# A change to a kernel

A Trainium2 kernel in raw Bass. Each change is traced through the code before it is run; then its result is given, and at the end why.

## The inputs

From the reference program:

~~~python
kernel_name = 'mk_adaln_attn_ffn_d1_seqx_r4_091a1c'
~~~

The reference program's inputs, by name, type and shape:

~~~text
x: float32 [32, 64, 1024]
itok_B_8_3872: int32 [32]
itok_B_0_15: int32 [32]
L0_cond_log_dt: float32 [64]
L0_cond_C: float32 [64, 64, 2]
L0_cond_log_A_real: float32 [64, 64]
L0_cond_A_imag: float32 [64, 64]
L0_cond_D: float32 [64]
L0_attn_Wq: float32 [1024, 1024]
L0_attn_Wk: float32 [256, 1024]
L0_attn_Wv: float32 [256, 1024]
L0_attn_Wo: float32 [1024, 1024]
L0_cond2_weights: float32 [16, 64, 64]
L0_ffn_W_base: float32 [1024, 1024]
L0_ffn_gate_W: float32 [8, 1024]
L0_ffn_A: float32 [8, 8, 1024]
L0_ffn_B: float32 [8, 1024, 8]
~~~

## The kernel

This version passes the check below. Parts that the changes do not touch are left out, as marked.

~~~python
from contextlib import ExitStack
import concourse.bass as bass
import numpy as np
from concourse import mybir
F32 = mybir.dt.float32
F32R = mybir.dt.float32r
I32 = mybir.dt.int32
U32 = mybir.dt.uint32
ALU = mybir.AluOpType
ACT = mybir.ActivationFunctionType
AX_X = mybir.AxisListType.X
P = 128
NB, S, L = 32, 64, 1024
TOK = NB * S
NJ = L // P
NMODE = 64
HD, NKV, REP = 32, 8, 4
NG = NKV // 4
NQT = NG * REP
NPAIR = NB // 2
# ... lines 21 to 23 left out
JOINT = [(0, 256), (256, 676), (676, NBASE)]
NCOND = 16
SCALING = 2.0
HB = 32
# ... lines 28 to 40 left out
CONSTS = {}
def _layout(*fields):
    at = 0
    for name, n in fields:
        CONSTS[name] = (at, n)
        at += n
    return at
NCONST = _layout(("ident", P), ("cos", S), ("sin", S), ("causal", S), ("pos", NJ), ("step", HB),
                 ("off", 3), ("off_rad", 3), ("half_pi", 1), ("chan", 1), ("iota8", NE))
def constants():
    t = np.zeros((P, NCONST), np.float32)
    def put(name, v):
        at, n = CONSTS[name]
        t[:, at:at + n] = v
    p = np.arange(P)
    put("ident", np.eye(P))
    inv_freq = (1.0 / np.float32(10000.0) ** (np.arange(0, HD, 2, dtype=np.float32) / HD)).astype(np.float32)
    freqs = np.outer(np.arange(S, dtype=np.float32), inv_freq).astype(np.float32)
    emb = np.concatenate([freqs, freqs], axis=-1)
    put("cos", np.cos(emb.astype(np.float64)).T[p % HD])
    sign = np.where(p % HD < HD // 2, -1.0, 1.0)[:, None]
    put("sin", sign * np.sin(emb.astype(np.float64)).T[p % HD])
# ... lines 63 to 75 left out
    return ap.unsqueeze(1).to_broadcast([ap.shape[0], n, ap.shape[1]])
def along(ap, n):
    return ap.unsqueeze(2).to_broadcast([ap.shape[0], ap.shape[1], n])
def build(nc, x_conv, x_nat, lens, cond, modes, d_skip,
          w_qk, w_v, w_o, w_cond, w_ffn, w_b, consts, out):
    ctx = ExitStack()
    with ctx:
        def sb(name, shape, dt=F32, stack=ctx):
            return stack.enter_context(nc.sbuf_tensor(name, shape, dt))
        def signal(name):
            return ctx.enter_context(nc.semaphore(name))
        def signals(name, ring):
            return [signal(f"{name}{i}") for i in range(ring)]
# ... lines 89 to 95 stand in the diff
        def C(name):
            at, n = CONSTS[name]
            return cst[:, at:at + n]
        s12 = ExitStack()
        y = [sb(f"y_{n}", [P, NJ, NB, S], F32R, s12) for n in ("hi", "lo")]
        WR = 3
        wraw = sb("wraw", [P, WR, NJ * P], F32, s12)
        wsp = [sb(f"w12_{n}", [P, WR, NJ * P], F32R, s12) for n in ("hi", "lo")]
        s1 = ExitStack()
        TR = 3
        toep = sb("toep", [P, TR, L], F32, s1)
        XH, XR = 2, 4
        xc = sb("xc", [P, XR, XH, NJ * NB], F32, s1)
# ... lines 109 to 126 left out
        rc = sb("rc", [P, RR, 512], F32, s2)
        rf = sb("rf", [P, RR, 512], F32, s2)
        SR = 3
        stg = [sb(f"stg_{n}", [P, SR, 512], F32R, s2) for n in ("hi", "lo")]
        s2.close()
        s12.close()
        s3 = ExitStack()
        wo = [sb(f"wo_{n}", [P, NQT, L], F32R, s3) for n in ("hi", "lo")]
        WS3 = 4
        wstage3 = sb("wstage3", [P, WS3, L], F32, s3)
        ot = [sb(f"ot_{n}", [P, 2, NQT, 2, S], F32R, s3) for n in ("hi", "lo")]
        xr = sb("xr", [P, 3, L], F32, s3)
        def k_slot(n):
# ... lines 140 to 161 stand in the diff
        xf_late = sb("xf_1", [P, 2, NJ, P], F32R, s4)
        WB_EARLY = 6
        wb_late = [sb(f"wb_{t}", [P, 2, NBASE], F32R, s4) for t in range(WB_EARLY, NJ)]
        NH = NE * RANK
        bexp_hi = sb("bexp_hi", [2 * NH, L], F32R, s4)
        bexp_lo = sb("bexp_lo", [2 * NH, L], F32R, s4)
        bexp_raw = sb("bexp_raw", [2 * NH, L], F32, s4)
        gt = sb("gt", [P, 8, NE], F32, s4)
        gi = sb("gi", [P, NE], U32, s4)
        gs = sb("gs", [P, 8], F32, s4)
        hw = sb("hw", [P, 2, NH], F32, s4)
        ht = sb("ht", [2 * NH, P], F32R, s4)
        late = 2 * L + 2 * NJ * P + 2 * (NJ - WB_EARLY) * NBASE + 3 * L + 10 * NE + 2 * NH + P
        sb("rest_of_wo", [P, 2 * NQT * L - late], F32, s4)
        WS4 = 3
        wstage4 = sb("wstage4", [P, WS4, NBASE], F32, s4)
        sb("ot_and_xr", [P, (WS3 * L + 4 * NQT * 2 * S + 3 * L) - WS4 * NBASE], F32, s4)
        x1 = [sb(f"x1_{n}", [P, L], F32, s4) for n in (0, 1)] + x1_late
        xf = [sb("xf_0", [P, 2, NJ, P], F32R, s4), xf_late]
        wb = [sb(f"wb_{t}", [P, 2, NBASE], F32R, s4) for t in range(WB_EARLY)] + wb_late
        s4.close()
        ld_cst, ld_prm, ld_len, ld_d = signal("ld_cst"), signal("ld_prm"), signal("ld_len"), signal("ld_d")
        ld_cond, ld_cmix = signal("ld_cond"), signal("ld_cmix")
        st_zero, st_k = signal("st_zero"), signals("st_k", 2)
        ld_toep, ld_xc = signals("ld_toep", TR), signals("ld_xc", XR)
# ... lines 187 to 193 stand in the diff
        a_set, v_set, v_rho, v_ang, v_cs = [signal(n) for n in (
            "a_set", "v_set", "v_rho", "v_ang", "v_cs")]
        g_zero, v_cidx, v_len, v_valid = [signal(n) for n in (
            "g_zero", "v_cidx", "v_len", "v_valid")]
        g_mag, a_mag, v_ph, v_round, a_sin, v_tab = [signal(n) for n in (
            "g_mag", "a_mag", "v_ph", "v_round", "a_sin", "v_tab")]
        pe_k, v_ke, v_k = [signal(n) for n in (
            "pe_k", "v_ke", "v_k")]
        pe_conv, v_mask, a_yhi, g_ylo = [signal(n) for n in (
# ... lines 203 to 225 stand in the diff
        PASSES = ((0, 0), (0, 1), (1, 0))
        names64 = ("dt", "ar", "rho", "rho32", "th", "k", "r", "vr", "v32", "e1", "tanh", "sh", "ch",
                   "cm1", "nr", "ni", "den", "t0", "t1", "t2", "gr", "gi", "cr", "ci")
        def M(name):
            return t64[:, names64.index(name), :]
        LOGDT, LOGA, AIM, CRE, CIM = (prm[:, i, :] for i in range(5))
        def load_parameters(sp):
            for half in (slice(0, NMODE), slice(NMODE, P)):
                sp.dma_start(prm[half, :, :], modes).then_inc(ld_prm, 16)
            sp.dma_start(cst[:], consts).then_inc(ld_cst, 16)
            sp.dma_start(d_row[:], d_skip.rearrange("(a h) -> a h", a=1)).then_inc(ld_d, 16)
            sp.dma_start(len_i[:], lens.partition_broadcast(P)).then_inc(ld_len, 16)
# ... lines 238 to 262 left out
        def exponents(gp, g):
            if 2 * g > 0:
                gp.wait_ge(v_tab, 2 * g)
            hs = slice(g * HGRP, (g + 1) * HGRP)
# ... lines 267 to 280 left out
        def phase_rates(v):
# ... lines 282 to 287 left out
            chain(v, v.tensor_scalar(M("k"), M("k"), ROUND, None, ALU.subtract))
# ... lines 289 to 293 left out
            chain(v, v.tensor_scalar(M("t1"), M("t0"), ROUND, None, ALU.subtract))
            v.scalar_tensor_tensor(M("v32"), M("vr"), float(HB), M("t1"), ALU.mult, ALU.subtract).then_inc(v_ang, 1)
            v.wait_ge(v_ang, 1)
        def phases(v, g):
            hs = slice(g * HGRP, (g + 1) * HGRP)
# ... lines 299 to 302 left out
            for i, part in enumerate((0, 0, 1)):
                v.tensor_scalar(rn[:, i, :], ph[:, part, :], C("off")[:, i:i + 1], ROUND, ALU.add, ALU.add).then_inc(v_ph, 1)
            v.wait_ge(v_ph, 5 * g + 5)
            for i, part in enumerate((0, 0, 1)):
                v.scalar_tensor_tensor(rn[:, i, :], rn[:, i, :], ROUND, ph[:, part, :],
                                                    ALU.subtract, ALU.subtract).then_inc(v_round, 1)
        def first_tables(v):
# ... lines 310 to 327 left out
            chain(v, v.tensor_tensor(M("gi"), M("t2"), M("k"), ALU.subtract))
# ... lines 329 to 334 left out
            v.tensor_tensor(M("cr"), M("t0"), M("t1"), ALU.subtract)
            chain(v, v.tensor_tensor(M("ci"), M("t2"), M("k"), ALU.add))
        def tables(v, g):
            hs = slice(g * HGRP, (g + 1) * HGRP)
# ... lines 339 to 342 left out
            chain(v, v.tensor_tensor(rn[:, 0, :], rn[:, 0, :], rn[:, 1, :], ALU.subtract))
# ... lines 344 to 348 left out
        def kernels_pe(pe, g):
# ... lines 350 to 352 left out
            for h in range(HGRP):
                cols = slice(h * HB, (h + 1) * HB)
                mm = pe.matmul(ps[0:HB, 4 + g % 2, cols], ltab[:, cols], rtab[:, cols], start=True, stop=True)
            mm.then_inc(pe_k, 1)
        def kernels_out(v, g):
# ... lines 358 to 360 left out
            v.tensor_copy(ksb[:, g % 2, :], ps[0:HB, 4 + g % 2, 0:GC]).then_inc(v_ke, 1)
# ... lines 362 to 372 left out
        def conv_loads(sp):
# ... lines 374 to 379 left out
            for h in range(S):
# ... lines 381 to 388 left out
                sp.dma_start(toep[:, h % TR, :], bass.AP(kpad, h * (KROW + 1), [[1, P], [1, L]])).then_inc(ld_toep[h % TR], 16)
# ... lines 390 to 392 left out
        def convolve(pe, h):
# ... lines 394 to 400 left out
            for d in range(NJ):
                mm = pe.matmul(ps[:, n % 4, i * 256 + d * NB:(i + 1) * 256], toep[:, h % TR, d * P:(d + 1) * P],
                               xc[:, (h // XH) % XR, h % XH, 0:(NJ - d) * NB], start=(d == 0), stop=(d == NJ - 1))
            mm.then_inc(pe_conv, 1)
# ... lines 405 to 410 left out
        def conv_masks(v):
# ... lines 412 to 420 left out
            for n in range(S // 2):
# ... lines 422 to 431 left out
                v.tensor_tensor(ym[:, n % 2, :, :], bank(n % 4).rearrange("p (i c) -> p i c", i=2),
# ... lines 433 to 435 left out
        def y_pair(part, n, i):
            return y[part][:, :, :, 2 * n + i]
        def ym_pair(n, i):
            return ym[:, n % 2, i, :].rearrange("p (j b) -> p j b", b=NB)
        def conv_hi(act):
# ... lines 441 to 444 left out
            for n in range(S // 2):
# ... lines 446 to 450 left out
                act.activation(y_pair(0, n, 0), ym_pair(n, 0), ACT.Copy)
                act.activation(y_pair(0, n, 1), ym_pair(n, 1), ACT.Copy).then_inc(a_yhi, 1)
        def conv_lo(gp):
# ... lines 454 to 456 left out
            for n in range(S // 2):
# ... lines 458 to 461 left out
                gp.tensor_tensor(y_pair(1, n, 0), ym_pair(n, 0), y_pair(0, n, 0).bitcast(F32), ALU.subtract)
                gp.tensor_tensor(y_pair(1, n, 1), ym_pair(n, 1), y_pair(0, n, 1).bitcast(F32), ALU.subtract).then_inc(g_ylo, 1)
        NU = NG + NQT
        def w_slot(m):
            return slice(0, 2) if m < 0 else slice((m + 2) % WR, (m + 2) % WR + 1)
# ... lines 467 to 478 left out
        def weight_hi(act, m):
            w_loaded(act, m)
            if w_users(m) > 0:
                act.wait_ge(pe_unit, w_users(m))
            act.activation(wsp[0][:, w_slot(m), :], wraw[:, w_slot(m), :], ACT.Copy).then_inc(a_whi, 1)
        def weight_lo(gp, m):
            gp.wait_ge(a_whi, m + 2)
            gp.tensor_tensor(wsp[1][:, w_slot(m), :], wraw[:, w_slot(m), :],
                                        wsp[0][:, w_slot(m), :].bitcast(F32), ALU.subtract).then_inc(g_wlo, 1)
        NVB = TOK // P // 2
        A, Z = NU - 2, NU - 1
        ORDER = [(m, g) for m in range(A) for g in range(4)] + \
                [(A, 0), (Z, 0), (A, 1), (A, 2), (A, 3), (Z, 1), (Z, 2), (Z, 3)]
        N_Z0, N_A3 = ORDER.index((Z, 0)), ORDER.index((A, 3))
        def next_weights(n):
            return Z if n == 4 * A - 2 else n // 4 + 1 if n % 4 == 0 and n // 4 + 1 < Z else None
        def qkv_transfers(sp):
# ... lines 496 to 506 stand in the diff
                    load_weights(sp, i // 4 + WR)
                if (m, g) == (NG + 1, 0):
                    for last in range(NVB + 4 * NG, NVB + 4 * NG + SR):
                        sp.wait_ge(st_stg[last % SR], 16 * 2 * (last // SR + 1))
                    load_kv(sp, 0)
                    load_kv(sp, 1)
                if (m, g) == (Z, 3):
                    sp.wait_ge(pe_unit, NU + 1)
                    load_q(sp, 1)
                    for t in range(WS3):
                        load_w3(sp, t)
                sp.wait_ge(a_rhi, i + 1)
                sp.wait_ge(v_rlo, i + 1)
                for part in range(2):
                    src = stg[part][:, n % SR, :]
                    if m < NG:
                        sp.dma_start(k_dram[part][m, :, g * 512:(g + 1) * 512], src.bitcast(F32)).then_inc(st_stg[n % SR], 16)
                    else:
                        sp.dma_start(q_dram[part][8 * g:8 * g + 8, :, m - NG, :].rearrange("b p s -> p b s"), src.rearrange("p (b s) -> p b s", s=S).bitcast(F32)).then_inc(st_stg[n % SR], 16)
                if (m, g) == (Z, 0):
                    for last in range(n - SR + 1, n + 1):
                        sp.wait_ge(st_stg[last % SR], 16 * 2 * (last // SR + 1))
                    sp.wait_ge(a_whi, NU + 1)
                    sp.wait_ge(g_wlo, NU + 1)
                    sp.wait_ge(pe_unit, NU - 1)
# ... lines 532 to 535 left out
            for t in range(WS3, NQT):
# ... lines 537 to 540 left out
            for n in range(NVB + 4 * NU - SR, NVB + 4 * NU):
                sp.wait_ge(st_stg[n % SR], 16 * 2 * (n // SR + 1))
        def qkv_matmuls(pe):
# ... lines 544 to 551 left out
            for n in range(NVB):
                for t in range(2):
                    tok = slice((2 * n + t) * P, (2 * n + t + 1) * P)
                    for j in range(NJ):
                        for a, b in PASSES:
                            mm = pe.matmul(ps[:, n, t * 256:(t + 1) * 256], yt[a][:, j, tok], wv[b][:, j, :],
                                           start=(j == 0 and a + b == 0), stop=(j == NJ - 1 and a == 1))
                mm.then_inc(pe_v, 1) if n < NVB - 1 else mm.then_inc(pe_unit, 1)
            for m, g in ORDER:
                if g == 0:
                    pe.wait_ge(a_whi, m + 2)
                    pe.wait_ge(g_wlo, m + 2)
                if (m, g) == (Z, 1):
# ... lines 565 to 571 stand in the diff
                for j in range(NJ):
                    for a, b in PASSES:
                        mm = pe.matmul(ps[:, 4 * (m % 2) + g, :], w[a][:, j, :], yt[b][:, j, g * 512:(g + 1) * 512],
                                       start=(j == 0 and a + b == 0), stop=(j == NJ - 1 and a == 1))
                mm.then_inc(pe_m, 1) if g < 3 else mm.then_inc(pe_unit, 1)
        def v_ready(eng, n):
            if n < NVB - 1:
                eng.wait_ge(pe_v, n + 1)
            else:
                eng.wait_ge(pe_unit, 1)
        def m_ready(eng, n):
            m, g = ORDER[n]
            if g < 3:
                if sum(other < 3 for _, other in ORDER[:n + 1]) > 0:
                    eng.wait_ge(pe_m, sum(other < 3 for _, other in ORDER[:n + 1]))
            else:
                eng.wait_ge(pe_unit, m + 2)
        def staging_free(eng, n):
            if n >= SR:
                eng.wait_ge(st_stg[(n - SR) % SR], 16 * 2 * ((n - SR) // SR + 1))
        def qkv_hi(act):
            act.wait_ge(g_ylo, S // 2)
# ... lines 594 to 600 stand in the diff
                act.wait_ge(g_rsum, n + 1)
                staging_free(act, NVB + n)
                act.activation(stg[0][:, (NVB + n) % SR, :], rf[:, n % RR, :], ACT.Copy).then_inc(a_rhi, 1)
                if n == N_Z0 + 1:
# ... lines 605 to 617 stand in the diff
                v.wait_ge(a_rhi, n + 1)
                v.tensor_tensor(stg[1][:, s, :], rf[:, n % RR, :], stg[0][:, s, :].bitcast(F32), ALU.subtract).then_inc(v_rlo, 1)
            for n in range(4 * NU):
                m, g = ORDER[n]
                m_ready(v, n)
                if n + 1 - RR > 0:
                    v.wait_ge(g_rsum, n + 1 - RR)
                acc = bank(4 * (m % 2) + g)
                v.stream_shuffle(rot[:, n % RR, :], acc, swap).then_inc(v_rot, 1)
                v.tensor_tensor(rc[:, n % RR, :].rearrange("p (b s) -> p b s", s=S),
                                            acc.rearrange("p (b s) -> p b s", s=S), across(C("cos"), 8), ALU.mult).then_inc(v_rcos, 1)
                if 1 <= n <= N_Z0:
                    rope_lo(n - 1)
                if n == N_A3 + 1:
                    sums(v, 0)
                if N_Z0 <= n < 4 * NU - 1:
                    rope_lo(n)
                if n == N_Z0:
                    v.wait_ge(a_whi, NU + 1)
                    v.wait_ge(g_wlo, NU + 1)
                    v.wait_ge(pe_unit, NU - 1)
                    v.memset(k_bd[0][:].bitcast(F32), 0.0).then_inc(v_zero3, 1)
                if n == N_A3:
                    scale_and_max(v, 0)
            scale_and_max(v, 1)
            rope_lo(4 * NU - 1)
        def qkv_rope_sin(gp):
            for n in range(4 * NU):
                if next_weights(n) is not None:
                    weight_lo(gp, next_weights(n))
                gp.wait_ge(v_rot, n + 1)
                r = rot[:, n % RR, :].rearrange("p (b s) -> p b s", s=S)
                gp.tensor_tensor(r, r, across(C("sin"), 8), ALU.mult).then_inc(g_rsin, 1)
                gp.wait_ge(g_rsin, n + 1)
                gp.wait_ge(v_rcos, n + 1)
                if n + 1 - RR > 0:
# ... lines 654 to 669 stand in the diff
        W4_TILES = {NUNIT: (0, 1, 2), NUNIT + 1: (3, 4, 5)}
        WO_TILES = {0: (0, 1), 1: (2, 3), 2: (4, 5, 6, 7)}
        WO_GP = (1, 3, 5)
        WO_AFTER_MAX, WO_AFTER_NORM = {2: (3,), 3: (5,)}, {1: (1,)}
        def wo_split(eng, t):
            eng.wait_ge(a_w3, t + 1)
            if sum(n not in WO_GP for n in range(t + 1)) > 0:
                eng.wait_ge(v_w3, sum(n not in WO_GP for n in range(t + 1)))
            if sum(n in WO_GP for n in range(t + 1)) > 0:
                eng.wait_ge(g_w3, sum(n in WO_GP for n in range(t + 1)))
        def wo_lo(eng, t):
            eng.wait_ge(a_w3, t + 1)
            ins = eng.tensor_tensor(wo[1][:, t, :], wstage3[:, t % WS3, :], wo[0][:, t, :].bitcast(F32), ALU.subtract)
            ins.then_inc(g_w3 if t in WO_GP else v_w3, 1)
# ... lines 684 to 696 stand in the diff
            for part in range(2):
                sp.dma_start(q_sb[i % 2][:, part, :, :, :].bitcast(F32), q_dram[part][2 * i:2 * i + 2].rearrange("b p t s -> p b t s")).then_inc(ld_q[i % 2], 16)
# ... lines 699 to 709 stand in the diff
                    act.wait_ge(pe_s, 2 * (i - 2) + 2)
            for part in range(2):
                for g in range(4):
# ... lines 713 to 731 stand in the diff
        def load_residual(sp, i):
            if i >= 3:
                sp.wait_ge(st_x1[(i - 3) % 3], 16 * ((i - 3) // 3 + 1))
            sp.dma_start(xr[:, i % 3, :], x_nat[i * P:(i + 1) * P, :]).then_inc(ld_x[i % 3], 16)
        def attention_transfers(sp):
            for i in range(NPAIR):
                if 1 <= i < NPAIR - 2:
                    load_q(sp, i + 2)
                if i + 3 < NPAIR:
                    load_kv(sp, i + 3)
                if i >= 1:
                    if i == NPAIR - 1:
# ... lines 744 to 749 left out
                    if i + 1 < NPAIR:
# ... lines 751 to 753 left out
            store_x1(sp, NPAIR - 1)
        def scores(pe, u):
            i, b = u // 2, u % 2
            pe.wait_ge(ld_q[i % 2], 16 * 2 * (i // 2 + 1))
            pe.wait_ge(a_kbd, 8 * (i + 1))
            if u > 0:
                pe.wait_ge(v_sc, u)
            pe.wait_ge(v_rcos, ORDER.index((A, 1)) + 1)
            for G in range(NG):
                for rp in range(2):
                    for a, c in PASSES:
                        mm = pe.matmul(ps[:, G, rp * 256:(rp + 1) * 256],
                                       q_sb[i % 2][:, a, b, G * REP + 2 * rp:G * REP + 2 * rp + 2, :],
                                       k_bd[i % 2][:, c, b, G, :], start=(a + c == 0), stop=(a == 1))
            mm.then_inc(pe_s, 1)
# ... lines 769 to 775 stand in the diff
                        at = G * 512 + rp * 256 + pair * P
                        mm = pe.transpose(ps[:, 2 + G, pair * 256 + rp * P:pair * 256 + (rp + 1) * P],
                                          sc[:, u % 2, at:at + P], C("ident"))
# ... lines 779 to 797 stand in the diff
                pe.wait_ge(a_othi, 2 * i + 2)
                pe.wait_ge(v_otlo, 2 * i + 2)
            if quarter % 2 == 0:
                if 2 * (i - 1) + n + 1 > 0:
                    pe.wait_ge(v_x1, 2 * (i - 1) + n + 1)
            for t in tiles:
                wo_split(pe, t)
                for a, c in PASSES:
                    mm = pe.matmul(ps[:, 6 + n, :], ot[a][:, i % 2, t, :, :], wo[c][:, t, n * 512:(n + 1) * 512],
                                   start=(t == 0 and a + c == 0), stop=(t == NQT - 1 and a == 1))
            mm.then_inc(pe_y, 1)
        def attention_matmuls(pe):
            scores(pe, 1)
            pe.wait_ge(v_rcos, 4 * NU)
            for w in HALF_SLOTS:
# ... lines 813 to 819 left out
                for part in (values, scores) if w < 2 else (scores, values):
                    u = w if part is values else w + 2
                    if u < NUNIT:
                        part(pe, u)
# ... lines 824 to 827 left out
        def scale_and_max(v, u):
            v.wait_ge(pe_s, u + 1)
            if u - 1 > 0:
                v.wait_ge(pe_t, u - 1)
            v.scalar_tensor_tensor(sc_groups(u), ps[:, 0:2, :].rearrange("p a (g k) -> p (a g) k", k=S),
# ... lines 833 to 835 left out
        def subtract_max(gp, u):
            gp.wait_ge(v_max, u + 1)
            gp.tensor_tensor(sc_groups(u), sc_groups(u), along(stat[:, u % 2, 0, :], S), ALU.subtract).then_inc(g_sub, 1)
# ... lines 839 to 843 left out
            v.tensor_reduce(stat[:, u % 2, 1, :], sc_groups(u), AX_X, ALU.add).then_inc(v_sum, 1)
            v.wait_ge(v_sum, u + 1)
            v.reciprocal(stat[:, u % 2, 2, :], stat[:, u % 2, 1, :]).then_inc(v_rec, 1)
        def normalise(gp, u):
            gp.wait_ge(v_rec, u + 1)
            gp.tensor_tensor(sc_groups(u), sc_groups(u), along(stat[:, u % 2, 2, :], S), ALU.mult).then_inc(g_prob, 1)
        def attention_softmax(v):
            for w in HALF_SLOTS:
                if w == 4:
                    v.wait_ge(ld_cond, 16)
                    for b in range(2):
                        r = slice(b * S, (b + 1) * S)
# ... lines 856 to 864 stand in the diff
                    i, n = (w - 1) // 2 - 1, (w - 1) % 2
                    v.wait_ge(pe_y, 4 * i + 2 * n + 2)
                    v.wait_ge(ld_x[i % 3], 16 * (i // 3 + 1))
                    x = xr[:, i % 3, n * 512:(n + 1) * 512]
                    v.tensor_tensor(x, bank(6 + n), x, ALU.add).then_inc(v_x1, 1)
                for t in W4_TILES.get(w, ()):
                    w4_lo(v, t)
                if w == NUNIT + 1:
                    xf_lo(v, 0)
                if w == 2:
                    wo_lo(v, 4)
                    wo_lo(v, 6)
                    wo_lo(v, 7)
                if w + 1 < NUNIT:
# ... lines 879 to 887 stand in the diff
                    scale_and_max(v, w + 2)
            i = NPAIR - 1
            v.wait_ge(pe_y, 4 * i + 4)
            x = xr[:, i % 3, 512:]
            v.tensor_tensor(x, bank(7), x, ALU.add).then_inc(v_x1, 1)
        def attention_scale(gp):
            for u in range(1, NUNIT):
                if u > 1:
                    subtract_max(gp, u)
                for t in WO_AFTER_MAX.get(u, ()):
                    wo_lo(gp, t)
                if u == 6:
                    zero_3(gp, mix)
                if 8 <= u < 8 + NPAIR:
                    gp.wait_ge(v_cidx, 2)
                    i = u - 8
                    gp.indirect_dma_start(craw[:, i, :], None, w_cond.rearrange("n c d -> (n c) d"),
                                          bass.IndirectOffsetOnAxis(ap=cidx[:, i:i + 1], axis=0))\
                      .then_inc(ld_cmix, 16)
                normalise(gp, u)
                for t in WO_AFTER_NORM.get(u, ()):
                    wo_lo(gp, t)
# ... lines 910 to 916 stand in the diff
                    act.wait_ge(v_rlo, 4 * NU)
                if 0 <= w < NUNIT:
# ... lines 919 to 940 stand in the diff
                if 0 <= w < NUNIT:
                    i = w // 2
# ... lines 943 to 954 stand in the diff
            if i >= 4:
                sp.wait_ge(st_out[(i - 4) % 4], 16 * ((i - 4) // 4 + 1))
            if i >= NPAIR - 3:
                sp.wait_ge(st_x1[i % 3], 16 * (i // 3 + 1))
            sp.dma_start(x1[i % 4][:], x1_dram[i * P:(i + 1) * P, :]).then_inc(ld_x1[i % 4], 16)
        def load_w4(sp, t):
            if t < WS4:
                wo_split(sp, NQT - 1)
            if t - WS4 + 1 > 0:
                sp.wait_ge(a_w4, t - WS4 + 1)
            if t - WS4 + 1 > 0:
                sp.wait_ge(v_w4, t - WS4 + 1)
            sp.dma_start(wstage4[:, t % WS4, :], w_ffn[:, t, :]).then_inc(ld_w4[t % WS4], 16)
        def ffn_transfers(sp):
            for t in range(WB_EARLY, WB_EARLY + 1):
                load_w4(sp, t)
            sp.wait_ge(pe_y, 4 * NPAIR)
# ... lines 972 to 975 left out
            for i in range(NPAIR + 1):
                if i + 2 < NPAIR:
                    load_x1(sp, i + 2)
                if 1 <= i < NPAIR:
# ... lines 980 to 982 left out
            for piece, (lo, hi) in enumerate(JOINT):
                sp.wait_ge(v_out, 3 * (NPAIR - 1) + piece + 1)
                cols = slice(max(lo - NPROJ, 0), hi - NPROJ)
                sp.dma_start(out[(NPAIR - 1) * P:, cols], x1[(NPAIR - 1) % 4][:, cols]).then_inc(st_last, 16)
            for i in range(NPAIR - 4, NPAIR - 1):
                sp.wait_ge(st_out[i % 4], 16 * (i // 4 + 1))
            sp.wait_ge(st_last, 16 * 3)
        def mix_channels(pe, i):
            pe.wait_ge(ld_x1[i % 4], 16 * (i // 4 + 1))
            pe.wait_ge(a_mix, 2)
            pe.wait_ge(v_sc, NUNIT)
            for half in range(2):
# ... lines 995 to 1001 left out
                for t in range(4):
                    at = (half * 4 + t) * P
                    mm = pe.matmul(ps[:, half, t * P:(t + 1) * P], x1[i % 4][:, at:at + P], mix[:, i, :],
                                   start=True, stop=True)
                mm.then_inc(pe_mix, 1)
        def joint_bank(i, piece):
            return ps[:, 2 + 3 * (i % 2) + piece, :]
        def own_experts(i):
            lo, hi = JOINT[0]
            return joint_bank(i, 0)[:, hi:hi + hi - NPROJ]
        def joint(pe, i, half):
            pe.wait_ge(a_xfhi, 2 * i + half + 1)
            pe.wait_ge(v_xflo, 2 * i + half + 1)
            if half == 0:
                if 3 * (i - 1) > 0:
                    pe.wait_ge(v_out, 3 * (i - 1))
                if i == 1:
                    pe.wait_ge(v_x1, 2 * NPAIR)
            tiles = range(half * 4, half * 4 + 4)
            if i == NPAIR - 1 and half == 1:
# ... lines 1022 to 1024 left out
            for t, pieces in order:
                pe.wait_ge(a_w4, t + 1)
                pe.wait_ge(v_w4, t + 1)
                for a, c in PASSES:
                    for piece in pieces:
                        lo, hi = JOINT[piece]
                        mm = pe.matmul(joint_bank(i, piece)[:, 0:hi - lo], xf[i % 2][:, a, t, :], wb[t][:, c, lo:hi],
                                       start=(t == 0 and a + c == 0), stop=(piece == 0 and t == NJ - 1 and a == 1))
                if t == NJ - 1 and pieces[0] == 0:
                    mm.then_inc(pe_f, 1)
        turned_h = ps[0:2 * NH, 1, 0:P]
        def turn_h(pe, i):
            pe.wait_ge(v_h, i + 1)
            pe.wait_ge(v_xflo, min(2 * (i + 2), 2 * NPAIR))
# ... lines 1039 to 1041 left out
        def experts(pe, i):
            pe.wait_ge(a_hthi, i + 1)
            pe.wait_ge(v_htlo, i + 1)
            for piece, (lo, hi) in enumerate(JOINT):
                col = slice(max(lo - NPROJ, 0), hi - NPROJ)
                dst = joint_bank(i, piece)[:, 0:hi - lo] if piece else own_experts(i)
                pe.matmul(dst, ht[:], bexp_hi[:, col], start=(piece == 0), stop=False)
                mm = pe.matmul(dst, ht[:], bexp_lo[:, col], start=False, stop=True)
                mm.then_inc(pe_out, 1)
        def ffn_matmuls(pe):
            for i in range(NPAIR + 1):
                if i < NPAIR:
# ... lines 1054 to 1056 left out
                if i + 1 < NPAIR:
# ... lines 1058 to 1062 left out
                if i < NPAIR:
                    joint(pe, i, 1)
        def xf_hi(act, i):
            if i - 1 > 0:
                act.wait_ge(pe_f, i - 1)
            for half in range(2):
                act.wait_ge(pe_mix, 2 * i + half + 1)
                act.activation(xf[i % 2][:, 0, half * 4:half * 4 + 4, :],
                                           bank(half).rearrange("p (t q) -> p t q", q=P), ACT.Copy).then_inc(a_xfhi, 1)
        def w4_hi(act, t):
            act.wait_ge(ld_w4[t % WS4], 16 * (t // WS4 + 1))
            act.activation(wb[t][:, 0, :], wstage4[:, t % WS4, :], ACT.Copy).then_inc(a_w4, 1)
        def w4_lo(v, t):
            v.wait_ge(a_w4, t + 1)
            v.tensor_tensor(wb[t][:, 1, :], wstage4[:, t % WS4, :], wb[t][:, 0, :].bitcast(F32),
                                      ALU.subtract).then_inc(v_w4, 1)
        def ffn_hi(act):
            act.wait_ge(pe_y, 4 * NPAIR)
# ... lines 1081 to 1083 left out
            act.activation(bexp_hi[:], bexp_raw[:], ACT.Copy).then_inc(a_p4, 1)
            for i in range(NPAIR + 1):
                if i >= 1:
# ... lines 1087 to 1093 left out
                    act.activation(ht[:], turned_h, ACT.Copy).then_inc(a_hthi, 1)
                if i + 1 < NPAIR:
                    xf_hi(act, i + 1)
        def ffn_expert_lo(gp):
            gp.wait_ge(a_p4, 1)
            gp.tensor_tensor(bexp_lo[:], bexp_raw[:], bexp_hi[:].bitcast(F32), ALU.subtract).then_inc(g_p4, 1)
# ... lines 1100 to 1134 left out
        def xf_lo(v, i):
            for half in range(2):
                v.wait_ge(a_xfhi, 2 * i + half + 1)
                dst, hi = (xf[i % 2][:, part, half * 4:half * 4 + 4, :] for part in (1, 0))
                v.tensor_tensor(dst, bank(half).rearrange("p (t q) -> p t q", q=P), hi.bitcast(F32),
                                            ALU.subtract).then_inc(v_xflo, 1)
        def ffn_gates(v):
            for t in range(WB_EARLY, NJ):
                w4_lo(v, t)
            for i in range(NPAIR + 1):
                if i >= 1:
                    gate(v, i - 1)
                    v.wait_ge(a_hthi, i)
                    v.tensor_tensor(ht[NH:, :], turned_h[NH:, :], ht[NH:, :].bitcast(F32), ALU.subtract).then_inc(v_htlo, 1)
                if i + 1 < NPAIR:
                    xf_lo(v, i + 1)
                if i >= 1:
                    v.wait_ge(v_base, i)
                    for piece, (lo, hi) in enumerate(JOINT):
                        v.wait_ge(pe_out, 3 * (i - 1) + piece + 1)
                        x = x1[(i - 1) % 4][:, max(lo - NPROJ, 0):hi - NPROJ]
                        total = joint_bank(i - 1, piece)[:, 0:hi - lo] if piece else own_experts(i - 1)
# ... lines 1157 to 1194 left out
def _layouts(i):
    def head_rows(w, heads):
        return w.reshape(-1, HD, L)[heads].reshape(-1, L)
# ... lines 1198 to 1200 left out
    q_heads = np.array([(4 * G + g) * REP + r for G in range(NG) for r in range(REP) for g in range(4)])
    wqk = np.concatenate([i["L0_attn_Wk"], head_rows(i["L0_attn_Wq"], q_heads)])
    wo = i["L0_attn_Wo"].reshape(L, -1, HD)[:, q_heads].reshape(L, NQT, P)
    ffn = np.concatenate([i["L0_ffn_gate_W"], i["L0_ffn_A"].reshape(NE * RANK, L), i["L0_ffn_W_base"]])
    return [
        x.reshape(NB, S, NJ, P)[..., ::-1].transpose(3, 1, 2, 0).reshape(P, S, NJ * NB),
        x.reshape(TOK, L),
# ... lines 1208 to 1211 left out
        wqk.reshape(NG + NQT, P, NJ, P).transpose(0, 3, 2, 1).reshape(NG + NQT, P, NJ * P),
# ... lines 1213 to 1219 left out
def kernel(**inputs):
# ... lines 1221 to 1224 left out
    for n, a in enumerate(_layouts({k: np.asarray(v) for k, v in inputs.items()})):
        a = np.ascontiguousarray(a)
        arrays[f"in_{n}_dram"] = a
        args.append(nc.dram_tensor(f"in_{n}_dram", a.shape, mybir.dt.from_np(a.dtype), kind="ExternalInput").ap())
    out = nc.dram_tensor("out_dram", (TOK, L), F32, kind="ExternalOutput").ap()
# ... lines 1230 to 1232 left out
~~~

## The check

Each version is built for the chip and then run in the instruction-level simulator with its race detector on. The run must end, and the outputs must be finite and agree with the reference within bounds. A version can fail by a data race, a semaphore race, a deadlock, NaN or inf, wrong values, a read of memory that it has not written, or a refusal by the build. The simulator fills memory that was never written with NaN and refuses most reads of bytes that still belong to an earlier tile.

## Change 1, to the kernel above

~~~diff
--- before.py
+++ after.py
@@ -89,7 +89,7 @@
         kpad = nc.dram_tensor("kpad", [S, KROW + 1], F32, kind="Internal")
         k_dram = [nc.dram_tensor(f"k_{n}", [NG, P, TOK], F32, kind="Internal").ap() for n in ("hi", "lo")]
         q_dram = [nc.dram_tensor(f"q_{n}", [NB, P, NQT, S], F32, kind="Internal").ap() for n in ("hi", "lo")]
-        v_dram = [nc.dram_tensor(f"v_{n}", [TOK, NKV * HD], F32, kind="Internal").ap() for n in ("hi", "lo")]
+        v_dram = nc.dram_tensor("v_rows", [TOK, NKV * HD], F32, kind="Internal").ap()
         x1_dram = nc.dram_tensor("x1_scratch", [TOK, L], F32, kind="Internal").ap()
         ps = ctx.enter_context(nc.psum_tensor("ps", [P, 8, 512], F32))
         cst = sb("cst", [P, NCONST])
@@ -140,22 +140,22 @@
             return sb(f"kbd_{n}", [P, 2, 2, NG, 4 * S], F32R, s3)
         def q_slot(n):
             return sb(f"q_{n}", [P, 2, 2, NQT, S], F32R, s3)
-        def v_slot(n):
-            return sb(f"vbd_{n}", [P, 2, 2, NG, 2, P], F32R, s3)
         k_1, q_1 = k_slot(1), q_slot(1)
         craw = sb("craw", [P, NPAIR, S], F32, s3)
         q_0, k_0 = q_slot(0), k_slot(0)
         sc = sb("sc", [P, 2, 1024], F32, s3)
-        v_0, v_1 = v_slot(0), v_slot(1)
-        q_sb, k_bd, v_bd = (q_0, q_1), (k_0, k_1), (v_0, v_1)
-        pt = [sb(f"pt_{n}", [P, 1024], F32R, s3) for n in ("hi", "lo")]
+        sb("rest_of_weights_and_rot", [P, 4096], F32, s3)
+        q_sb, k_bd = (q_0, q_1), (k_0, k_1)
+        pt = sb("pt", [P, 1024], F32, s3)
+        sb("rest_of_rf", [P, 1024], F32, s3)
         mix = sb("mix", [P, NPAIR, P], F32, s3)
         sb("rest_of_stg", [P, (2 * SR * 512) - NPAIR * P], F32, s3)
         stat = sb("stat", [P, 2, 3, 16], F32, s3)
         cidx_i = sb("cidx_i", [P, NB], I32, s3)
         cidx = sb("cidx", [P, NPAIR], U32, s3)
         kc = sb("kc", [P, 2, 2, NG, P], F32R, s3)
-        vc = sb("vc", [P, 2, 2, 2, NKV * HD], F32R, s3)
+        VR = 4
+        vc = sb("vc", [P, VR, 2, NKV * HD], F32, s3)
         s3.close()
         s4 = ExitStack()
         x1_late = [sb(f"x1_{n}", [P, L], F32, s4) for n in (2, 3)]
@@ -187,7 +187,7 @@
         ld_w = signals("ld_w", WR)
         st_stg = signals("st_stg", SR)
         ld_w3, ld_q, ld_k = signals("ld_w3", WS3), signals("ld_q", 2), signals("ld_k", 2)
-        ld_v, ld_x = signals("ld_v", 2), signals("ld_x", 3)
+        ld_v, ld_x = signals("ld_v", VR), signals("ld_x", 3)
         st_x1, st_last = signals("st_x1", 3), signal("st_last")
         ld_w4, ld_p4 = signals("ld_w4", WS4), signal("ld_p4")
         ld_x1, st_out = signals("ld_x1", 4), signals("st_out", 4)
@@ -203,23 +203,22 @@
             "pe_conv", "v_mask", "a_yhi", "g_ylo")]
         a_whi, g_wlo, pe_unit = [signal(n) for n in (
             "a_whi", "g_wlo", "pe_unit")]
-        pe_v, a_vhi, v_vlo = [signal(n) for n in (
-            "pe_v", "a_vhi", "v_vlo")]
+        pe_v, a_v = signal("pe_v"), signal("a_v")
         pe_m, v_rot, v_rcos, g_rsin, g_rsum, a_rhi, v_rlo = [signal(n) for n in (
             "pe_m", "v_rot", "v_rcos", "g_rsin", "g_rsum", "a_rhi", "v_rlo")]
         v_zero3, g_zero3, a_w3, v_w3, g_w3 = [signal(n) for n in (
             "v_zero3", "g_zero3", "a_w3", "v_w3", "g_w3")]
         pe_s, v_sc, v_max, g_sub, a_exp, v_sum, v_rec, g_prob = [signal(n) for n in (
             "pe_s", "v_sc", "v_max", "g_sub", "a_exp", "v_sum", "v_rec", "g_prob")]
-        pe_t, a_pthi, v_ptlo, pe_o, a_othi, v_otlo, pe_y, v_x1 = [signal(n) for n in (
-            "pe_t", "a_pthi", "v_ptlo", "pe_o", "a_othi", "v_otlo", "pe_y", "v_x1")]
+        pe_t, a_pt, v_pt, pe_o, a_othi, v_otlo, pe_y, v_x1 = [signal(n) for n in (
+            "pe_t", "a_pt", "v_pt", "pe_o", "a_othi", "v_otlo", "pe_y", "v_x1")]
         a_p4, g_p4, a_w4, v_w4 = [signal(n) for n in (
             "a_p4", "g_p4", "a_w4", "v_w4")]
         pe_mix, a_xfhi, v_xflo = [signal(n) for n in (
             "pe_mix", "a_xfhi", "v_xflo")]
         pe_f, v_gate, a_gate, v_h, pe_ht, a_hthi, v_htlo, pe_out, v_out = [signal(n) for n in (
             "pe_f", "v_gate", "a_gate", "v_h", "pe_ht", "a_hthi", "v_htlo", "pe_out", "v_out")]
-        a_mix, a_kbd, a_vbd = signal("a_mix"), signal("a_kbd"), signal("a_vbd")
+        a_mix, a_kbd = signal("a_mix"), signal("a_kbd")
         v_wts, v_base = signal("v_wts"), signal("v_base")
         def bank(n):
             return ps[:, n, :]
@@ -496,11 +495,10 @@
             load_weights(sp, 1)
             load_weights(sp, 2)
             for n in range(NVB):
-                sp.wait_ge(a_vhi, n + 1)
-                sp.wait_ge(v_vlo, n + 1)
-                for part in range(2):
-                    dst = v_dram[part][2 * n * P:(2 * n + 2) * P, :].rearrange("(t p) d -> p t d", p=P)
-                    sp.dma_start(dst, stg[part][:, n % SR, :].rearrange("p (t d) -> p t d", t=2).bitcast(F32)).then_inc(st_stg[n % SR], 16)
+                sp.wait_ge(a_v, n + 1)
+                for t in range(2):
+                    tok = slice((2 * n + t) * P, (2 * n + t + 1) * P)
+                    sp.dma_start(v_dram[tok, :], stg[0][:, n % SR, t * 256:(t + 1) * 256].bitcast(F32)).then_inc(st_stg[n % SR], 16)
             for i, (m, g) in enumerate(ORDER):
                 n = NVB + i
                 if i % 4 == 0 and i // 4 + WR < NU:
@@ -565,7 +563,7 @@
                     scores(pe, 0)
                 w = [x[:, w_slot(m).start, :].rearrange("p (j d) -> p j d", j=NJ) for x in wsp]
                 if m < 2:
-                    pe.wait_ge(v_vlo, 4 * m + g + 1)
+                    pe.wait_ge(a_v, 4 * m + g + 1)
                 else:
                     if 4 * (m - 2) + g + 1 > 0:
                         pe.wait_ge(v_rcos, 4 * (m - 2) + g + 1)
@@ -594,7 +592,7 @@
             for n in range(NVB):
                 v_ready(act, n)
                 staging_free(act, n)
-                act.activation(stg[0][:, n % SR, :], bank(n), ACT.Copy).then_inc(a_vhi, 1)
+                act.activation(stg[0][:, n % SR, :].bitcast(F32), bank(n), ACT.Copy).then_inc(a_v, 1)
             for n in range(4 * NU):
                 if next_weights(n) is not None:
                     weight_hi(act, next_weights(n))
@@ -605,13 +603,7 @@
                     place_k(act, 0)
                 if n == N_A3:
                     exponentials(act, 0)
-                if n == N_A3 + 1:
-                    place_v(act, 0)
         def qkv_rope(v):
-            for n in range(NVB):
-                v.wait_ge(a_vhi, n + 1)
-                v.tensor_tensor(stg[1][:, n % SR, :], bank(n), stg[0][:, n % SR, :].bitcast(F32),
-                                           ALU.subtract).then_inc(v_vlo, 1)
             swap = [(i + HD // 2) % HD for i in range(HD)]
             def rope_lo(n):
                 s = (NVB + n) % SR
@@ -654,16 +646,12 @@
                     gp.wait_ge(v_rlo, n + 1 - RR)
                 gp.tensor_tensor(rf[:, n % RR, :], rot[:, n % RR, :], rc[:, n % RR, :], ALU.add).then_inc(g_rsum, 1)
                 if n == N_A3:
-                    gp.wait_ge(pe_unit, NU)
-                    zero_3(gp, v_bd[0])
                     subtract_max(gp, 0)
                 if n == N_A3 + 1:
                     normalise(gp, 0)
             subtract_max(gp, 1)
             gp.wait_ge(pe_unit, NU + 1)
             zero_3(gp, k_bd[1])
-            gp.wait_ge(g_rsum, 4 * NU)
-            zero_3(gp, v_bd[1])
         NUNIT = 2 * NPAIR
         HALF_SLOTS = range(NUNIT + 2)
         INV_SQRT = 1.0 / float(np.sqrt(HD))
@@ -684,13 +672,13 @@
         def load_kv(sp, i):
             if 8 * (i - 1) > 0:
                 sp.wait_ge(a_kbd, 8 * (i - 1))
-            if 4 * (i - 1) > 0:
-                sp.wait_ge(a_vbd, 4 * (i - 1))
+            if i >= VR:
+                sp.wait_ge(pe_o, 2 * (i - VR) + 2)
             for part in range(2):
                 sp.dma_start(kc[:, i % 2, part, :, :].bitcast(F32), k_dram[part][:, :, i * P:(i + 1) * P].rearrange("t p k -> p t k")).then_inc(ld_k[i % 2], 16)
-            for part in range(2):
-                for x in range(2):
-                    sp.dma_start(vc[x * S:(x + 1) * S, i % 2, part, :, :].bitcast(F32), v_dram[part][i * P:(i + 1) * P, :].rearrange("(b k) c -> k b c", b=2)).then_inc(ld_v[i % 2], 16)
+            for x in range(2):
+                sp.dma_start(vc[x * S:(x + 1) * S, i % VR, :, :],
+                             v_dram[i * P:(i + 1) * P, :].rearrange("(b k) c -> k b c", b=2)).then_inc(ld_v[i % VR], 16)
         def load_q(sp, i):
             if 2 * (i - 2) + 2 > 0:
                 sp.wait_ge(pe_s, 2 * (i - 2) + 2)
@@ -699,11 +687,16 @@
         def load_w3(sp, t):
             if t >= WS3:
                 wo_split(sp, t - WS3)
-            sp.dma_start(wstage3[:, t % WS3, :], w_o[:, t, :]).then_inc(ld_w3[t % WS3], 16)
+            x, rep = t // REP, t % REP
+            for G in range(NG):
+                for pair in range(2):
+                    c, g = G * 2 + pair, pair * 2 + x
+                    sp.dma_start(wstage3[c * HD:(c + 1) * HD, t % WS3, :],
+                                 w_o[g * HD:(g + 1) * HD, G * REP + rep, :]).then_inc(ld_w3[t % WS3], 16)
         def zero_3(gp, tensor):
             gp.memset(tensor[:].bitcast(F32), 0.0).then_inc(g_zero3, 1)
         def place_k(act, i):
-            act.wait_ge(v_zero3, 1) if i == 0 else act.wait_ge(g_zero3, 2)
+            act.wait_ge(v_zero3, 1) if i == 0 else act.wait_ge(g_zero3, 1)
             act.wait_ge(ld_k[i % 2], 16 * 2 * (i // 2 + 1))
             if i >= 2:
                 if 2 * (i - 2) + 2 > 0:
@@ -713,19 +706,6 @@
                     rows = slice(g * HD, (g + 1) * HD)
                     act.activation(k_bd[i % 2][rows, part, :, :, g * S:(g + 1) * S].rearrange("p b t k -> p t b k"),
                                               kc[rows, i % 2, part, :, :].rearrange("p t (b k) -> p t b k", b=2), ACT.Copy).then_inc(a_kbd, 1)
-        def place_v(act, i):
-            act.wait_ge(g_zero3, 1 if i == 0 else 3)
-            act.wait_ge(ld_v[i % 2], 16 * 4 * (i // 2 + 1))
-            if i >= 2:
-                if 2 * (i - 2) + 2 > 0:
-                    act.wait_ge(pe_o, 2 * (i - 2) + 2)
-            for part in range(2):
-                for x in range(2):
-                    rows = slice(x * S, (x + 1) * S)
-                    slot = v_bd[i % 2][rows, part, :, :, :, :].rearrange("p b t m c -> p (b t) (m c)")
-                    dst = bass.AP(slot.tensor, slot.offset + x * HD, [list(slot.ap[0]), [2 * P, 2 * NG], [P + 64, 2], [1, HD]])
-                    src = vc[rows, i % 2, part, :, :].rearrange("p b (t m c) -> p (b t) m c", t=NG, m=2)
-                    act.activation(dst, src[:, :, :, x * HD:(x + 1) * HD], ACT.Copy).then_inc(a_vbd, 1)
         def store_x1(sp, i):
             sp.wait_ge(v_x1, 2 * i + 2)
             sp.dma_start(x1_dram[i * P:(i + 1) * P, :], xr[:, i % 3, :]).then_inc(st_x1[i % 3], 16)
@@ -769,7 +749,8 @@
         def turn_probs(pe, u):
             pe.wait_ge(g_prob, u + 1)
             if u > 0:
-                pe.wait_ge(v_ptlo, u)
+                pe.wait_ge(a_pt, u)
+                pe.wait_ge(v_pt, u)
             for G in range(NG):
                 for rp in range(2):
                     for pair in range(2):
@@ -779,19 +760,27 @@
             mm.then_inc(pe_t, 1)
         def values(pe, u):
             i, b = u // 2, u % 2
-            pe.wait_ge(a_vbd, 4 * (i + 1))
-            pe.wait_ge(a_pthi, u + 1)
-            pe.wait_ge(v_ptlo, u + 1)
-            if u - 1 > 0:
-                pe.wait_ge(v_otlo, u - 1)
+            pe.wait_ge(ld_v[i % VR], 16 * 2 * (i // VR + 1))
+            if u > 0:
+                pe.wait_ge(a_othi, u)
+                pe.wait_ge(v_otlo, u)
             for G in range(NG):
+                if G == 0:
+                    pe.wait_ge(a_pt, u + 1)
+                else:
+                    pe.wait_ge(v_pt, u + 1)
                 for pair in range(2):
-                    for a, c in PASSES:
+                    for x in range(2):
+                        c, rows = G * 2 + pair, slice(x * S, (x + 1) * S)
+                        head = (G * 4 + pair * 2 + x) * HD
                         at = G * 512 + pair * 256
-                        mm = pe.matmul(ps[:, 4 + u % 2, G * 256:(G + 1) * 256], v_bd[i % 2][:, c, b, G, pair, :],
-                                       pt[a][:, at:at + 256], start=(pair == 0 and a + c == 0),
-                                       stop=(pair == 1 and a == 1))
+                        mm = pe.matmul(ps[c * HD:(c + 1) * HD, 4 + x, 0:256],
+                                       vc[rows, i % VR, b, head:head + HD], pt[rows, at:at + 256], start=True, stop=True)
             mm.then_inc(pe_o, 1)
+        def o_banks():
+            return ps[:, 4:6, 0:256].rearrange("p x (r q) -> p x r q", q=S)
+        def o_heads(part, u):
+            return ot[part][:, u // 2 % 2, :, u % 2, :].rearrange("p (x r) q -> p x r q", x=2)
         def project(pe, i, quarter):
             n, tiles = quarter // 2, range(quarter % 2 * 4, quarter % 2 * 4 + 4)
             if quarter == 0:
@@ -856,9 +845,10 @@
                         v.tensor_scalar(cidx[r, :], cidx_i[r, b::2], float(S), C("chan")[r, :],
                                                     ALU.mult, ALU.add).then_inc(v_cidx, 1)
                 if 0 <= w < NUNIT:
-                    v.wait_ge(a_pthi, w + 1)
-                    v.tensor_tensor(pt[1][:], ps[:, 2:4, :].rearrange("p a c -> p (a c)"),
-                                                pt[0][:].bitcast(F32), ALU.subtract).then_inc(v_ptlo, 1)
+                    v.wait_ge(pe_t, w + 1)
+                    if w > 0:
+                        v.wait_ge(pe_o, w)
+                    v.tensor_copy(pt[:, 512:], bank(3)).then_inc(v_pt, 1)
                 if w == 1:
                     wo_lo(v, 2)
                 if w >= 3:
@@ -879,9 +869,7 @@
                     sums(v, w + 1)
                 if w < NUNIT:
                     v.wait_ge(a_othi, w + 1)
-                    v.tensor_tensor(ot[1][:, (w // 2) % 2, :, w % 2, :],
-                                                bank(4 + w % 2).rearrange("p (t q) -> p t q", q=S),
-                                                ot[0][:, (w // 2) % 2, :, w % 2, :].bitcast(F32), ALU.subtract).then_inc(v_otlo, 1)
+                    v.tensor_tensor(o_heads(1, w), o_banks(), o_heads(0, w).bitcast(F32), ALU.subtract).then_inc(v_otlo, 1)
                 if w == 0:
                     wo_lo(v, 0)
                 if w + 2 < NUNIT:
@@ -910,7 +898,7 @@
         def attention_hi(act):
             def wo_hi(w):
                 for t in WO_TILES[w]:
-                    act.wait_ge(ld_w3[t % WS3], 16 * (t // WS3 + 1))
+                    act.wait_ge(ld_w3[t % WS3], 16 * 4 * (t // WS3 + 1))
                     act.activation(wo[0][:, t, :], wstage3[:, t % WS3, :], ACT.Copy).then_inc(a_w3, 1)
             for w in HALF_SLOTS:
                 if w == 0:
@@ -919,22 +907,20 @@
                     act.wait_ge(pe_t, w + 1)
                     if w > 0:
                         act.wait_ge(pe_o, w)
-                    act.activation(pt[0][:], ps[:, 2:4, :].rearrange("p a c -> p (a c)"), ACT.Copy).then_inc(a_pthi, 1)
+                    act.activation(pt[:, 0:512], bank(2), ACT.Copy).then_inc(a_pt, 1)
                 if w in (1, 2):
                     wo_hi(w)
                 if w + 1 < NUNIT:
                     exponentials(act, w + 1)
                 if w == 0:
                     place_k(act, 1)
-                if w == 1:
-                    place_v(act, 1)
                 for t in W4_TILES.get(w, ()):
                     w4_hi(act, t)
                 if w == NUNIT:
                     xf_hi(act, 0)
                 if w == 8 + NPAIR:
                     act.wait_ge(ld_cmix, 16 * NPAIR)
-                    act.wait_ge(g_zero3, 4)
+                    act.wait_ge(g_zero3, 2)
                     for b in range(2):
                         r = slice(b * S, (b + 1) * S)
                         act.activation(mix[r, :, b * S:(b + 1) * S], craw[r, :, :], ACT.Copy).then_inc(a_mix, 1)
@@ -943,12 +929,9 @@
                     act.wait_ge(pe_o, w + 1)
                     if 4 * (i - 1) > 0:
                         act.wait_ge(pe_y, 4 * (i - 1))
-                    act.activation(ot[0][:, i % 2, :, w % 2, :],
-                                               bank(4 + w % 2).rearrange("p (t q) -> p t q", q=S), ACT.Copy).then_inc(a_othi, 1)
+                    act.activation(o_heads(0, w), o_banks(), ACT.Copy).then_inc(a_othi, 1)
                 if w == 0:
                     wo_hi(w)
-                if w >= 2 and w % 2 == 0 and (w + 2) // 2 < NPAIR:
-                    place_v(act, (w + 2) // 2)
                 if w % 2 == 1 and (w + 3) // 2 < NPAIR:
                     place_k(act, (w + 3) // 2)
         def load_x1(sp, i):
~~~

### Trace

1. The hunks, in order.
- `v_dram` becomes one F32 tensor.
- s3 layout: `v_bd` goes, pads of 4096 and 1024 floats come, `pt` is one F32 tensor, `vc` is `[P, 4, 2, 256]` F32.
- `ld_v` becomes a ring of VR=4; `a_v`, `a_pt`, `v_pt` replace `a_vhi/v_vlo`, `a_pthi/v_ptlo`; `a_vbd` goes.
- V stores: two DMAs per n from `stg[0]` on `st_stg`.
- `qkv_matmuls` waits on `a_v`; `qkv_hi` copies V as F32; `place_v` and V's lo pass go.
- Two `zero_3` calls go, with `pe_unit >= NU` and `g_rsum >= 4*NU`.
- `load_kv`: waits on `pe_o`, slot `i % VR`.
- `load_w3`: four DMAs of 32 partitions, permuted.
- `place_k` waits `g_zero3 >= 1`; `turn_probs` waits on `a_pt`, `v_pt`.
- `values`: fp32 matmuls, 64 rows, into `ps[c*32:(c+1)*32, 4+x, 0:256]`; `o_banks`, `o_heads`.
- Vector copies bank 3, Scalar bank 2, into `pt`; `ld_w3` count ×4; `mix` waits `g_zero3 >= 2`.

2. Space. Each `v_bd` slot held 2·2·2·2·128 = 2048 floats, two slots 4096, equal to the pad. `pt` 2×1024 becomes 1024+1024. `vc` 2·2·2·256 = 2048 becomes 4·2·256 = 2048. Every address stays where it was.

3. V stores. n=0 writes tokens 0..127 and 128..255 from columns 0:256 and 256:512, matching `ps[:, n, t*256:(t+1)*256]`. Two DMAs per n keep `16 * 2 * (n // SR + 1)` right. `staging_free(act, n)` guards the slot. `stg[1]` is now first written by `rope_lo`, after `a_rhi >= n+1`, and that copy follows `staging_free(act, NVB+n)`. NVB = 8; m=0 reuses banks 0..3, m=1 banks 4..7, behind `a_v >= 4m+g+1`, and Scalar is the only reader of those banks left. Vector's first read of such a bank follows `m_ready`, hence `a_v`.

4. `g_zero3`. Increments now: `k_bd[1]` (1), `mix` at u=6 (2). `place_k(1)` needs 1, `mix` needs 2. Can the two memsets finish out of order? Between them `normalise(gp, u)` waits on `v_rec`, and `place_k(act, 1)` at w=0 has already passed count 1 before `scores(2)`, long before u=6. The removed `pe_unit >= NU` and `g_rsum >= 4*NU` guarded only the `v_bd` zeroing; `subtract_max(0)` keeps `v_max >= 1`.

5. `vc` ring. `load_kv` runs for i=0,1 in the QKV phase, and `load_kv(i+3)` in the attention loop gives 3..15; the call for i=2 stands in lines left out. i=3: slot 3, no `pe_o` wait, first use. i=4: slot 0, `pe_o >= 2`, values(0) and values(1) done. i=15: slot 3, `pe_o >= 24`, units 22 and 23 of pair 11. `values` waits 32·(i//4+1): two DMAs per load, so i=15 needs 128, four loads on `ld_v[3]`. The next load on a slot follows `pe_o`, which follows that wait, so no later increment fills the count.

6. Deadlock through `pe_o`? `load_kv(4)` also waits `a_kbd >= 24`, `place_k(2)` at Scalar's w=1, which comes after `act.wait_ge(pe_o, 2)` in that same slot. The new wait is thus already met when the old one is. Values(u) needs `a_othi >= u`, `v_otlo >= u` from slot u−1; Vector reaches `v_otlo` after `sums(v, w+1)`, which depends on scores(w+1), issued before values(w+1). No cycle forms.

7. V data reach `values` after the stores? `load_kv(0)` follows waits for last = 16,17,18: `st_stg[1] >= 192`, `st_stg[2] >= 192`, `st_stg[0] >= 224`, covering all eight V stores. `vc` bytes sit after `stat`, `cidx`, `kc`, at unchanged addresses, past the s2 staging that the pad `rest_of_stg` closes; slots 0 and 1 cover the first 1024 floats of the old region.

8. `pt`. Scalar writes `pt[:, 0:512]` after `pe_t >= w+1` and `pe_o >= w`; Vector writes `pt[:, 512:]` with the same two waits. They read different banks, 2 and 3. `turn_probs(u)` rewrites both banks after `a_pt >= u`, `v_pt >= u`. At w=0, does `pt` overlay live `rot/rc/rf` bytes? The old `pt[0]` covered these same 1024 floats and was written by Scalar after `act.wait_ge(v_rlo, 4*NU)`. The upper half now comes from Vector, without that wait. The last readers of `rf` are Scalar's hi copy and `rope_lo(4*NU-1)`; `rope_lo` waits `a_rhi >= 4*NU`, which follows `g_rsum >= 4*NU`, so GpSimd and Scalar are finished. What remains is Vector's own earlier read, in the engine's FIFO queue, followed by its write. If the bytes are `rf`'s, that is a write after a read on one engine; the exact overlay depends on allocation lines left out. Vector's write waits only on `pe_t >= 1`, and the line issuing `turn_probs(0)` is left out.

9. Banks 4 and 5. Each unit now fills both, so values(u) waits for both readers of u−1. Scalar reads after `pe_o >= w+1`, Vector after `a_othi >= w+1`, so the two never overlap. For u=0, `attention_matmuls` waits `v_rcos >= 4*NU`. Row tiles: x=0 (partitions 0..63) writes bank 4, x=1 (64..127) bank 5. The Trainium skill, "PSUM — Partial Sum Buffer", warns that different row tiles must not write one bank together, while column tiles may; here each bank sees one row tile and four column tiles c=0..3 at partitions 0, 32, 64, 96. All have `start=True, stop=True`, nothing accumulates, and columns 0:256 are written on all 128 partitions before `o_banks` reads them.

10. Operand legality. `vc[rows]` and `pt[rows]` both start at 0 or 64, both F32; the output starts at 0/32/64/96, which the Trainium skill, "TensorE: Matmul & The Clock Gate", lists as valid tile positions. Vector's subtract has one PSUM and one SBUF input, each with three free dims.

11. Indices. A score block has partitions (rep in pair rp, query) and columns (g, key); `at = G*512 + rp*256 + pair*128` takes g = 2·pair, 2·pair+1. After the transpose, partitions are (x, key), columns pair·256 + (rep 0..3, query). `vc` holds all keys on both halves; head `(G*4 + pair*2 + x)`. Output: partition block c = 2G+pair, bank x, columns (rep, query); `o_heads` gives t = 4x+rep. `load_w3`: t=5 has x=1, rep=1; G=1, pair=0 gives c=2, g=1, source `w_o[32:64, 5]`, q_heads index G=1, r=1, g=1: kv head 5, and `values` puts head 4+0+1 = 5 in block 2, bank 5. They agree. Four DMAs per t match `16 * 4 * (t // WS3 + 1)`; reloads follow `wo_split(sp, t-WS3)`.

12. Weighing. No printed count, index or bank conflicts. The riskiest new access is Vector's write of `pt[:, 512:]` over QKV-phase bytes at w=0, closed against other engines by `v.wait_ge(a_rhi, n + 1)` in `rope_lo(4*NU-1)`; next comes the tiled write into banks 4 and 5, closed by `4 + x` and the `a_othi`/`v_otlo` waits. The forecast is a pass, with a race the likeliest alternative.

Verdict before the run: it passes the check (chance of passing: 66 in 100).

### Result

The version passed the check. It also gave the right result on a Trainium2 chip.

## Why change 1 passed

A near version failed with a data race:

~~~text
PsumBankConflict: PSUM bank conflict (core 0): PE WRITE(ps) and the earlier DVE READ(ps) both use PSUM bank 4, partitions 0-31, and nothing orders them: the earlier instruction is DVE instruction #322 and engine PE is only synchronized with DVE instructions through #321.
Prior Instruction I-3050 : DVE TensorTensor wait:S[a_othi]>=1 out=[dt.float32r@ot_lo_set:[[2048, 128], [128, 8], [1, 64]]] in=[dt.float32@ps_set+2048:[[4096, 128], [512, 2], [1, 256]], dt.float32@ot_hi_set:[[2048, 128], [128, 8], [1, 64]]] op=AluOpType.subtract  update:S[v_otlo]++1
[cut]
~~~

From that version to this one:

~~~diff
--- before.py
+++ after.py
@@ -762,7 +762,7 @@
             i, b = u // 2, u % 2
             pe.wait_ge(ld_v[i % VR], 16 * 2 * (i // VR + 1))
-            if u > 1:
-                pe.wait_ge(a_othi, u - 1)
-                pe.wait_ge(v_otlo, u - 1)
+            if u > 0:
+                pe.wait_ge(a_othi, u)
+                pe.wait_ge(v_otlo, u)
             for G in range(NG):
                 if G == 0:
@@ -775,9 +775,9 @@
                         head = (G * 4 + pair * 2 + x) * HD
                         at = G * 512 + pair * 256
-                        mm = pe.matmul(ps[c * HD:(c + 1) * HD, 4 + x, u % 2 * 256:(u % 2 + 1) * 256],
+                        mm = pe.matmul(ps[c * HD:(c + 1) * HD, 4 + x, 0:256],
                                        vc[rows, i % VR, b, head:head + HD], pt[rows, at:at + 256], start=True, stop=True)
             mm.then_inc(pe_o, 1)
-        def o_banks(u):
-            return ps[:, 4:6, u % 2 * 256:(u % 2 + 1) * 256].rearrange("p x (r q) -> p x r q", q=S)
+        def o_banks():
+            return ps[:, 4:6, 0:256].rearrange("p x (r q) -> p x r q", q=S)
         def o_heads(part, u):
             return ot[part][:, u // 2 % 2, :, u % 2, :].rearrange("p (x r) q -> p x r q", x=2)
@@ -870,5 +870,5 @@
                 if w < NUNIT:
                     v.wait_ge(a_othi, w + 1)
-                    v.tensor_tensor(o_heads(1, w), o_banks(w), o_heads(0, w).bitcast(F32), ALU.subtract).then_inc(v_otlo, 1)
+                    v.tensor_tensor(o_heads(1, w), o_banks(), o_heads(0, w).bitcast(F32), ALU.subtract).then_inc(v_otlo, 1)
                 if w == 0:
                     wo_lo(v, 0)
@@ -930,5 +930,5 @@
                     if 4 * (i - 1) > 0:
                         act.wait_ge(pe_y, 4 * (i - 1))
-                    act.activation(o_heads(0, w), o_banks(w), ACT.Copy).then_inc(a_othi, 1)
+                    act.activation(o_heads(0, w), o_banks(), ACT.Copy).then_inc(a_othi, 1)
                 if w == 0:
                     wo_hi(w)
~~~

The tightest place is PSUM banks 4 and 5. `values` now writes both for every unit, through `ps[c * HD:(c + 1) * HD, 4 + x, 0:256]`, and Vector reads both through `o_banks()`. The line `pe.wait_ge(v_otlo, u)` under `if u > 0:` keeps this right: unit u's matmuls start only after Vector's subtract for unit u−1, which itself follows `v.wait_ge(a_othi, w + 1)`.

The near version alternated column halves, `u % 2 * 256`, and waited one unit further back under `if u > 1:`. Its message names the subtract at w=0: it waits `S[a_othi]>=1` and reads from offset 2048 = 4·512, two banks of 256 columns. The PE write is likely `values(1)` with c=0 and x=0, columns 256:512 of bank 4, partitions 0-31; for u=1 it waited on neither `a_othi` nor `v_otlo`. The bytes are disjoint, but bank and quadrant are shared.

The rule comes from the Trainium skill, "PSUM — Partial Sum Buffer": two engines in one bank and quadrant collide even at different addresses. The message agrees. Before change 1 the same lag, `pe.wait_ge(v_otlo, u - 1)`, was safe because `4 + u % 2` alternated whole banks. Alternating halves with the tighter waits was not run.

The trace in hindsight. Step 9 decided it: each unit fills both banks, so `values(u)` waits for both readers of u−1. Step 12 ranked that place second, yet the near version broke there. Step 8's open doubt, Vector's write of `pt[:, 512:]` at w=0, drew no report from the race detector, and the chip's result was right. Steps 5, 7 and 8 rested partly on left-out lines: the load for i=2, the overlay of `vc` and `pt` on earlier buffers, and the issue of `turn_probs(0)`.

To carry over. When a change alters which PSUM banks a matmul's output uses per trip, recount the wait on the previous readers by bank and quadrant, not by column. If nothing else orders the previous trip's readers, a lag of two trips is safe only while consecutive trips use different banks or quadrants.
